# A change to a kernel

A Trainium2 kernel in raw Bass for eight cores. Each change is traced through the code before it is run; then its result is given, and at the end why.

## The inputs

From the reference program:

~~~python
kernel_name = 'mk_seq_postln_d1_jaxref_1024_c28d5e'
def setup_inputs(seed: int = 0):
    np.random.seed(seed)
    _w = jnp.asarray
    def _L0_attn_setup():
        import jax, jax.numpy as jnp
        import numpy as np
        DIM = 1024
        B, S = (4, 4096)
        key = jax.random.key(seed)
        ks = jax.random.split(key, 8)
        scale = 1.0 / np.sqrt(DIM)
        x = jax.random.normal(ks[0], (B, S, DIM), dtype=jnp.float32)
        Wk = jax.random.normal(ks[1], (DIM, DIM), dtype=jnp.float32) * scale
        Wv = jax.random.normal(ks[2], (DIM, DIM), dtype=jnp.float32) * scale
        Wr = jax.random.normal(ks[3], (DIM, DIM), dtype=jnp.float32) * scale
        Wo = jax.random.normal(ks[4], (DIM, DIM), dtype=jnp.float32) * scale
        time_decay = jax.random.normal(ks[5], (DIM,), dtype=jnp.float32) * 0.01 - 5.0
        time_first = jax.random.normal(ks[6], (DIM,), dtype=jnp.float32) * 0.01
        return {'x': x, 'Wk': Wk, 'Wv': Wv, 'Wr': Wr, 'Wo': Wo, 'time_decay': time_decay, 'time_first': time_first}
    _L0_attn_in = _L0_attn_setup()
    def _L0_ffn_setup():
        import jax, jax.numpy as jnp
        import numpy as np
        IN_F = 1024
        OUT_F = 1024
        N_EXPERTS = 8
        TOP_K = 2
        key = jax.random.key(seed)
        ks = jax.random.split(key, 5)
        scale_in = 1.0 / np.sqrt(IN_F)
        x = jax.random.normal(ks[0], (4, 2048, IN_F), dtype=jnp.float32)
        W_experts = jax.random.uniform(ks[1], (N_EXPERTS, OUT_F, IN_F), jnp.float32, -scale_in, scale_in)
        b_experts = jax.random.uniform(ks[2], (N_EXPERTS, OUT_F), jnp.float32, -scale_in, scale_in)
        W_router = jax.random.uniform(ks[3], (N_EXPERTS, IN_F), jnp.float32, -scale_in, scale_in)
        b_router = jax.random.uniform(ks[4], (N_EXPERTS,), jnp.float32, -scale_in, scale_in)
        return {'x': x, 'W_experts': W_experts, 'b_experts': b_experts, 'W_router': W_router, 'b_router': b_router}
    _L0_ffn_in = _L0_ffn_setup()
    _d = {
        "L0_attn_x": _L0_attn_in["x"],
        "L0_attn_Wk": _L0_attn_in["Wk"],
        "L0_attn_Wv": _L0_attn_in["Wv"],
        "L0_attn_Wr": _L0_attn_in["Wr"],
        "L0_attn_Wo": _L0_attn_in["Wo"],
        "L0_attn_time_decay": _L0_attn_in["time_decay"],
        "L0_attn_time_first": _L0_attn_in["time_first"],
        "L0_ffn_W_experts": _L0_ffn_in["W_experts"],
        "L0_ffn_b_experts": _L0_ffn_in["b_experts"],
        "L0_ffn_W_router": _L0_ffn_in["W_router"],
        "L0_ffn_b_router": _L0_ffn_in["b_router"],
    }
    _x0 = _d["L0_attn_x"]
    _d["L0_attn_x"] = jax.random.normal(jax.random.fold_in(jax.random.key(seed), 1), (8, 2048, 1024), dtype=_x0.dtype)
    del _x0
    return _d
~~~

## The kernel

This version passes the check below. Parts that the changes do not touch are left out, as marked.

~~~python
import numpy as np
import concourse.bass as bass
import concourse.mybir as mybir
from concourse.bass_utils import run_bass_kernel_spmd
from contextlib import ExitStack
F32 = mybir.dt.float32
BF16 = mybir.dt.bfloat16
I32 = mybir.dt.int32
AF = mybir.ActivationFunctionType
ALU = mybir.AluOpType
AX = mybir.AxisListType
T = 2048
D = 1024
DC = 8
NE = 8
NCH = 4
TT = 16
TA = 10
TB = TT - TA
# ... lines 20 to 25 stand in the diff
    nc = bass.Bass("TRN2", target_bir_lowering=False)
    xh = nc.dram_tensor("xh", [NCH, 4, 128, 1024], F32, kind="ExternalInput").ap()
    xt = nc.dram_tensor("xt", [T, D], F32, kind="ExternalInput").ap()
    wp = nc.dram_tensor("wp", [DC, 3, 128, 1024], F32, kind="ExternalInput").ap()
    wo = nc.dram_tensor("wo", [D, D], F32, kind="ExternalInput").ap()
    we = nc.dram_tensor("we", [NE, D, D], F32, kind="ExternalInput").ap()
    wrt = nc.dram_tensor("wrt", [128, DC * NE], F32, kind="ExternalInput").ap()
# ... lines 33 to 36 left out
    out = nc.dram_tensor("out", [T, D], F32, kind="ExternalOutput").ap()
    xs_d = nc.dram_tensor("xs_d", [NT * 128, D], BF16).ap()
    ys_d = nc.dram_tensor("ys_d", [NT * 128, D], BF16).ap()
    with ExitStack() as outer:
        def osb(name, shape, dt=F32, st=outer):
# ... lines 42 to 47 stand in the diff
        low_q = osb("low_q", [128, 128], BF16)
        sum_q = osb("sum_q", [128, 128], BF16)
        one24 = osb("one24", [128, 24], BF16)
        wrt_sb = osb("wrt_sb", [128, DC * NE], BF16)
        brt_sb = osb("brt_sb", [128, NE])
# ... lines 53 to 58 left out
        eidx = osb("eidx", [128, NE])
        kthr = osb("kthr", [128, 32])
        jidx = osb("jidx", [128, NT])
# ... lines 62 to 74 stand in the diff
        ohA, ohB = osb("ohA", [128, 16 * TA]), osb("ohB", [128, 16 * TB])
        rca, rcb = osb("rca", [128, 8 * TA]), osb("rcb", [128, 8 * TA])
        rcc = osb("rcc", [128, 16 * TA])
        rcd = osb("rcd", [128, 8 * TB])
        selb = osb("selb", [128, 8 * TA], BF16)
        incb = osb("incb", [128, 8 * TA], BF16)
        mx1, mx2 = osb("mx1", [128, TT]), osb("mx2", [128, TT])
# ... lines 82 to 87 left out
        te = osb("te", [1, NT], I32)
        slot = osb("slot", [128, 2 * TT], I32)
        gate = osb("gate", [128, 2 * TT])
        den = osb("den", [128, TT])
        gdA, gdB = osb("gdA", [128, 8 * TA], BF16), osb("gdB", [128, 8 * TB], BF16)
        with ExitStack() as ph0:
            iota_c = osb("iota_c", [128, 128], I32, ph0)
# ... lines 95 to 125 stand in the diff
        d_x = [None] + [sem(f"d_x{c}") for c in range(1, NCH)]
        d_w = [sem(f"d_w{i}") for i in range(24)]
        d_we = [sem(f"d_we{e}") for e in range(NE)]
        d_xr = [sem(f"d_xr{i}") for i in range(3)]
        d_zero = sem("d_zero")
# ... lines 131 to 139 stand in the diff
        pe_v, pe_k, pe_r = sem("pe_v"), sem("pe_k"), sem("pe_r")
# ... lines 141 to 150 stand in the diff
        def xcol(c, dc):
            o = 7 * 1024 + dc % 2 * 512
            return W[c % 2 * 4 + dc // 2][:, o:o + 512]
        def wcol(ec, kind, dc):
            n = ec * 3 + kind
# ... lines 156 to 162 stand in the diff
        def _(g):
            def xpiece(c, i, s):
# ... lines 165 to 169 left out
            def expert(e, dcs=range(DC)):
                for dc in dcs:
                    g.dma_start(out=W[dc][:, e * 1024:(e + 1) * 1024],
                                in_=we[e, dc * 128:(dc + 1) * 128, :]).then_inc(d_we[e], 16)
# ... lines 174 to 190 left out
            g.dma_start(out=wob[:].rearrange("p (dc o) -> p dc o", dc=DC),
                        in_=wo.rearrange("(dc p) o -> p dc o", p=128)).then_inc(d_wo, 16)
            g.dma_start(out=wrt_sb[:], in_=wrt[:, :]).then_inc(d_wrt, 16)
            g.wait_ge(pe_r, 8)
# ... lines 195 to 198 left out
            g.wait_ge(pe_r, 16)
            for i in range(4):
                xpiece(3, i, d_x[3])
            expert(2)
            expert(3)
            def scatter(tiles, s):
                for t in tiles:
                    for k in range(2):
                        g.indirect_dma_start(
# ... lines 208 to 250 stand in the diff
            def unit(c, ec, kinds=(0, 1, 2)):
                u = c * DC + ec
                for kind in kinds:
                    done = (pe_v, pe_k, pe_r)[kind]
                    n = 3 * u + kind
                    if c == 0:
                        t.wait_ge(d_w[ec * 3 + kind], 16)
                    if c and ec == 0 and kind == 0:
                        t.wait_ge(d_x[c], 64)
                    if n >= 4:
                        t.wait_ge((v_ev, kv_done, th_ev)[(n - 4) % 3], (n - 4) // 3 + 1)
                    for dc in range(DC):
                        if n == 0 and dc % 2 == 0:
                            t.wait_ge(d_x0[dc // 2], 16)
                        ins = t.matmul(psP[n % 4][:, :], wcol(ec, kind, dc), xcol(c, dc),
                                       start=(dc == 0), stop=(dc == DC - 1))
# ... lines 267 to 284 stand in the diff
                        ins = t.matmul(ps[:, h * 512:(h + 1) * 512],
                                       X1[:, i * 1024 + dc * 128:i * 1024 + (dc + 1) * 128],
# ... lines 287 to 330 stand in the diff
                        t.wait_ge(d_we[e], 16 * DC)
                    t.wait_ge(te_done, 1)
                if j == EARLY:
# ... lines 334 to 348 stand in the diff
                for v in (col, col + 512):
                    for dc in range(DC):
                        t.free_register(t.to_reg(v * 2 + (W0 + dc * 16384)))
                    t.free_register(t.to_reg(v * 2))
                t.free_register(t.to_reg(col + 512))
# ... lines 354 to 362 stand in the diff
                    src = (bass.AP(gdA, i, [[8 * TA, 128], [TA, 8]]) if i < TA
                           else bass.AP(gdB, i - TA, [[8 * TB, 128], [TB, 8]]))
                    ins = t.transpose(psT[0:8, k * 128:(k + 1) * 128], src, ident[:])
                ins.then_inc(pe_gt, 1)
            def bias(i):
                t.wait_ge(gT_ev, i // 8 + 1)
                if i == 0:
                    t.wait_ge(d_bex, 16)
                    t.wait_ge(slot_done, 2)
                else:
                    t.wait_ge(bia_done, i)
                for h, ps in ((0, psB), (1, psR)):
                    ins = t.matmul(ps[:, :], gT[:, i % 8 * 128:(i % 8 + 1) * 128], bexb[:, h * 512:(h + 1) * 512],
# ... lines 376 to 481 stand in the diff
            nstep = 0
            def step(ins):
                nonlocal nstep
                nstep += 1
                ins.then_inc(dve_step, 1)
                v.wait_ge(dve_step, nstep)
            def ts(o, i, s1, op0, s2=None, op1=None):
                if op1 is None:
                    return v.tensor_scalar(out=o, in0=i, scalar1=s1, scalar2=None, op0=op0)
                return v.tensor_scalar(out=o, in0=i, scalar1=s1, scalar2=s2, op0=op0, op1=op1)
            def tt(o, a, b, op):
                return v.tensor_tensor(out=o, in0=a, in1=b, op=op)
            def unit(c, ec):
# ... lines 495 to 497 left out
                v.wait_ge(pe_k, u + 1)
                if u:
                    v.wait_ge(attn_done, u)
                tt(kv[:], psP[(3 * u + 1) % 4][:, :], vb[b][:], ALU.mult).then_inc(kv_done, 1)
# ... lines 502 to 509 left out
                if c < NCH - 1:
                    v.tensor_copy(out=carry[:, ec:ec + 1], in_=st[:, 512:513])
                step(v.scalar_tensor_tensor(out=kv[:], in0=kv[:], scalar=eucol[:, ec:ec + 1],
                                            in1=st[:, 0:512], op0=ALU.mult, op1=ALU.add))
                v.wait_ge(th_ev, u + 1)
                v.scalar_tensor_tensor(
                    out=bass.AP(X1, c * 4096 + ec * 128, [[TT * 1024, 128], [1024, 4], [1, 128]]),
# ... lines 517 to 537 stand in the diff
                    return bass.AP(buf, o, [[buf.shape[1], 128], [nt, 8], [1, nt]])
                def te_(buf, o=0):
                    return bass.AP(buf, o, [[buf.shape[1], 128], [1, nt], [nt, 8]])
                def per_tile(buf):
                    return bass.AP(buf, grp * TA, [[buf.shape[1], 128], [0, 8], [1, nt]])
# ... lines 543 to 555 left out
            def top2(grp):
# ... lines 557 to 572 left out
                v.tensor_tensor_scan(out=incb[:, 0:n], data0=(segA, segB)[grp][:, 0:n], data1=selb[:, 0:n],
                                     initial=0.0, op0=ALU.mult, op1=ALU.add).then_inc(sel_done, 1)
            def slots(grp):
                nt, et, te_, per_tile, per_exp = views(grp)
# ... lines 577 to 583 stand in the diff
                    step(tt(cmpb[:, 0:256].rearrange("p (e k) -> p e k", e=8), cnt,
                            bass.AP(kthr, 0, [[32, 128], [0, 8], [1, 32]]), ALU.is_ge))
                    step(v.reduce_sum(out=bass.AP(segs, 0, [[32, 128], [1, 8], [24, 2]]),
                                      in_=cmpb[:, 0:256].rearrange("p (e g k) -> p e g k", e=8, g=2), axis=AX.X))
# ... lines 588 to 593 left out
                    src, lim, beg = rk, per_exp(segs), per_exp(cbeg)
                else:
# ... lines 596 to 607 left out
                    src, lim, beg = et(rcd), per_exp(segs, 24), per_exp(tsm)
# ... lines 609 to 613 left out
                ts(bass.AP(slot, grp * TA, [[2 * TT, 128], [TT, 2], [1, nt]]), both, 128.0,
                   ALU.mult).then_inc(slot_done, 1)
# ... lines 616 to 629 left out
                ts(te[:, js], tec[:, js], 1024.0, ALU.mult).then_inc(te_done, 1)
            def gates(grp):
                nt, et, te_, per_tile, per_exp = views(grp)
                lg, gd = ((lgA, gdA), (lgB, gdB))[grp]
                t0 = grp * TA
                own = slice(t0, t0 + nt)
                n = nt * 8
                tt(et(rca), et(lg), per_tile(mx1), ALU.subtract).then_inc(dl_done, 1)
                v.wait_ge(ex_done, grp + 1)
                step(v.reduce_sum(out=den[:, own], in_=te_(rcb), axis=AX.X))
                step(v.reciprocal(out=den[:, own], in_=den[:, own]))
                step(tt(et(rcb), et(rcb), per_tile(den), ALU.mult))
                both = pairs(grp, rcb)
                v.tensor_copy(out=bass.AP(gate, t0, [[2 * TT, 128], [TT, 2], [1, nt]]), in_=both)
                tt(gd[:, 0:n], rcc[:, 0:n], rcc[:, n:2 * n], ALU.add).then_inc(gate_done, 1)
            def bias(i):
                v.wait_ge(pe_bia, i + 1)
                if i == 0:
                    v.wait_ge(d_scA, 16 * 2 * TA)
                for h, ps in ((0, psB), (1, psR)):
                    o = i * 1024 + h * 512
# ... lines 651 to 671 stand in the diff
                ins.then_inc(dg_done, 1)
            v.memset(sum_q[:], 1.0 / 128)
            v.memset(one24[:], 1.0)
            v.memset(eps[:], EPS)
            v.memset(segA[:], 1.0)
            v.memset(segB[:], 1.0)
            v.memset(X1[:, 15 * 1024:16 * 1024], 0.0).then_inc(zero_done, 1)
# ... lines 679 to 684 left out
            ts(low_q[:], iota_c[:], 0.0, ALU.is_le, -1.0 / 128, ALU.mult).then_inc(consts_done, 1)
# ... lines 686 to 694 left out
            v.wait_ge(d_zero, 16)
            norm(8)
            norm(9)
            for ec in range(DC):
                unit(3, ec)
# ... lines 700 to 727 stand in the diff
            def step(ins):
                nonlocal nstep
                nstep += 1
                ins.then_inc(act_step, 1)
                s.wait_ge(act_step, nstep)
            s.preload_act_table_set("exp_and_others")
# ... lines 734 to 738 left out
            s.wait_ge(consts_done, 1)
            def vcopy(c, ec):
                u = c * DC + ec
                s.wait_ge(pe_v, u + 1)
                if u >= 2:
                    s.wait_ge(kv_done, u - 1)
                s.activation(out=vb[u % 2][:], in_=psP[3 * u % 4][:, :], func=AF.Copy,
                             scale=0.5).then_inc(v_ev, 1)
            def rgate(c, ec):
                u = c * DC + ec
                s.wait_ge(pe_r, u + 1)
                if u >= 2:
# ... lines 751 to 793 stand in the diff
                s.wait_ge(dl_done, grp + 1)
                s.activation(out=rcb[:, 0:n], in_=rca[:, 0:n], func=AF.Exp).then_inc(ex_done, 1)
            def gtc(b):
                s.wait_ge(pe_gt, b + 1)
                s.copy(out=gT[:], in_=psT[0:8, :]).then_inc(gT_ev, 1)
# ... lines 799 to 886 stand in the diff
                    sy.wait_ge(d_scA, 16 * 2 * TA)
# ... lines 888 to 904 stand in the diff
           L0_attn_time_decay, L0_attn_time_first,
           L0_ffn_W_experts, L0_ffn_b_experts, L0_ffn_W_router, L0_ffn_b_router):
    global _NC_CACHE
    B = L0_attn_x.shape[0]
    assert L0_attn_x.shape == (8, T, D)
# ... lines 910 to 935 left out
~~~

## The check

Each version is built for the chip and then run in the instruction-level simulator with its race detector on. The run must end, and the outputs must be finite and agree with the reference within bounds. A version can fail by a data race, a semaphore race, a deadlock, NaN or inf, wrong values, a read of memory that it has not written, or a refusal by the build. The simulator fills memory that was never written with NaN and refuses most reads of bytes that still belong to an earlier tile.

## Change 1, to the kernel above

~~~diff
--- before.py
+++ after.py
@@ -20,6 +20,7 @@
 EARLY = 13
 NT = 39
 ATILES = 27
+TD = 8
 EPS = 1e-5
 W0 = 16512
 def build_nc():
@@ -42,6 +43,9 @@
             return st.enter_context(nc.sbuf_tensor(name, shape, dt))
         def sem(name):
             return outer.enter_context(nc.semaphore(name))
+        with ExitStack() as end:
+            zt = [osb(f"zt{i}", [128, 1024], F32, end) for i in range(TT - TD)]
+            gt = [[osb(f"gt{i}_{k}", [128, 1024], BF16, end) for k in range(2)] for i in range(TB)]
         W = [osb(f"W{dc}", [128, NE * 1024], BF16) for dc in range(DC)]
         X1 = osb("X1", [128, TT * 1024], BF16)
         ident = osb("ident", [128, 128], BF16)
@@ -62,13 +66,12 @@
         segA = osb("segA", [128, 8 * TA], BF16)
         segB = osb("segB", [128, 8 * TB], BF16)
         bns = osb("bns", [128, 24])
-        mv = osb("mv", [128, 4])
+        mv1, mv2 = osb("mv1", [128, 2 * TT]), osb("mv2", [128, 2 * TT])
         rs1 = osb("rs1", [128, TT])
         nm1 = osb("nm1", [128, TT])
         rs2 = osb("rs2", [128, TT])
         nm2 = osb("nm2", [128, TT])
-        var1, neg1 = osb("var1", [128, TT]), osb("neg1", [128, TT])
-        var2, neg2 = osb("var2", [128, TT]), osb("neg2", [128, TT])
+        neg1, neg2 = osb("neg1", [128, TT]), osb("neg2", [128, TT])
         lnv = osb("lnv", [128, 2 * TT])
         eps = osb("eps", [128, 1])
         lgA, lgB = osb("lgA", [128, 8 * TA]), osb("lgB", [128, 8 * TB])
@@ -95,31 +98,35 @@
             cmpA = osb("cmpA", [128, 32 * 8], BF16, ph0)
         ph1 = outer.enter_context(ExitStack())
         kv = osb("kv", [128, 512], F32, ph1)
-        st = osb("st", [128, 513], F32, ph1)
         vb = [osb(f"vb{i}", [128, 512], BF16, ph1) for i in range(2)]
         th = [osb(f"th{i}", [128, 512], F32, ph1) for i in range(2)]
+        st = osb("st", [128, 513], F32, ph1)
         xr = [osb(f"xr{i}", [128, 1024], F32, ph1) for i in range(3)]
         x1T = osb("x1T", [128, 1024], BF16, ph1)
         wob = osb("wob", [128, DC * 1024], BF16, ph1)
         ph1.close()
-        xs = [osb(f"xs{i}", [128, 1024], BF16) for i in range(3)]
         xsT = [osb(f"xsT{i}", [128, 1024], BF16) for i in range(2)]
+        with ExitStack() as ph3:
+            x1Tb = [osb(f"x1Tb{i}", [128, 1024], BF16, ph3) for i in range(2)]
+        gT = osb("gT", [NE, 1024], BF16)
+        bexb = osb("bexb", [NE, D], BF16)
+        xsT.append(osb("xsT2", [128, 1024], BF16))
         yb = [osb(f"yb{i}", [128, 1024], BF16) for i in range(3)]
-        g1b = [osb(f"g1b{i}", [128, 1024], BF16) for i in range(2)]
-        g2b = [osb(f"g2b{i}", [128, 1024], BF16) for i in range(2)]
-        bexb = osb("bexb", [NE, D], BF16)
-        gT = osb("gT", [NE, 1024], BF16)
+        g1b = [osb(f"g1b{i}", [128, 1024], BF16) for i in range(3)]
+        g2b = [osb(f"g2b{i}", [128, 1024], BF16) for i in range(3)]
         with ExitStack() as ph2:
             cmpB = osb("cmpB", [128, 26 * 24], BF16, ph2)
         z = [osb(f"z{i}", [128, 1024]) for i in range(3)]
+        def x1T_of(i):
+            return x1Tb[i - 13] if i in (13, 14) else x1T
         psR = outer.enter_context(nc.psum_tensor("psR", [128, 512], F32))
+        psY = outer.enter_context(nc.psum_tensor("psY", [128, 1024], F32))
         with ExitStack() as q1:
             psT = q1.enter_context(nc.psum_tensor("psT", [128, 1024], BF16))
-            psY = q1.enter_context(nc.psum_tensor("psY", [128, 1024], F32))
-            psP = [q1.enter_context(nc.psum_tensor(f"psP{i}", [128, 512], F32)) for i in range(4)]
         psB = outer.enter_context(nc.psum_tensor("psB", [128, 512], F32))
-        psX = [outer.enter_context(nc.psum_tensor(f"psX{i}", [128, 1024], BF16)) for i in range(2)]
-        pr = [outer.enter_context(nc.psum_tensor(f"pr{i}", [128, 1024], F32)) for i in range(2)]
+        with ExitStack() as q2:
+            psP = [q2.enter_context(nc.psum_tensor(f"psP{i}", [128, 512], F32)) for i in range(4)]
+        pr = [outer.enter_context(nc.psum_tensor(f"pr{i}", [128, 1024], F32)) for i in range(2)] + [psY]
         d_small = sem("d_small")
         d_wrt, d_bex, d_wo = sem("d_wrt"), sem("d_bex"), sem("d_wo")
         d_x0 = [sem(f"d_x0_{i}") for i in range(4)]
@@ -131,9 +138,12 @@
         d_scA, d_scB = sem("d_scA"), sem("d_scB")
         d_xs = [sem(f"d_xs{i}") for i in range(3)]
         d_ys = [sem(f"d_ys{i}") for i in range(3)]
-        d_g1 = [sem(f"d_g1_{i}") for i in range(2)]
-        d_g2 = [sem(f"d_g2_{i}") for i in range(2)]
+        d_g1 = [sem(f"d_g1_{i}") for i in range(3)]
+        d_g2 = [sem(f"d_g2_{i}") for i in range(3)]
+        d_gt = [sem(f"d_gt{i}") for i in range(TB)]
+        d_x1T = [sem(f"d_x1T{i}") for i in range(3)]
         d_out = [sem(f"d_out{i}") for i in range(3)]
+        d_outt = sem("d_outt")
         zero_done = sem("zero_done")
         iota_done, consts_done = sem("iota_done"), sem("consts_done")
         lam_done, decay_done = sem("lam_done"), sem("decay_done")
@@ -141,10 +151,10 @@
         v_ev, kv_done, th_ev, attn_done = sem("v_ev"), sem("kv_done"), sem("th_ev"), sem("attn_done")
         dve_step, act_step = sem("dve_step"), sem("act_step")
         pe_y, y_done, ln_done, x1_done = sem("pe_y"), sem("y_done"), sem("ln_done"), sem("x1_done")
-        pe_tp, x1T_ev, pe_rt = sem("pe_tp"), sem("x1T_ev"), sem("pe_rt")
+        pe_rt = sem("pe_rt")
         sel_done, pe_rank, slot_done, te_done = sem("sel_done"), sem("pe_rank"), sem("slot_done"), sem("te_done")
         dl_done, ex_done, gate_done = sem("dl_done"), sem("ex_done"), sem("gate_done")
-        pe_ft, xsT_ev, pe_fm, yb_ev = sem("pe_ft"), sem("xsT_ev"), sem("pe_fm"), sem("yb_ev")
+        pe_fm, yb_ev = sem("pe_fm"), sem("yb_ev")
         pe_gt, gT_ev, pe_bia, bia_done = sem("pe_gt"), sem("gT_ev"), sem("pe_bia"), sem("bia_done")
         dg_done, pe_sum = sem("dg_done"), sem("pe_sum")
         z1_done, z_done, ln2_done, o_done = sem("z1_done"), sem("z_done"), sem("ln2_done"), sem("o_done")
@@ -156,7 +166,7 @@
             o = (4 + n // 8) * 1024 + dc * 128
             return W[n % 8][:, o:o + 128]
         def dcol_of(i, k):
-            o = (i - TA) * 1024 + k * 128
+            o = ((i - TD) * 2 + k) * 128
             return X1[:, o:o + 128]
         block = outer.enter_context(nc.Block())
         @block.gpsimd
@@ -208,43 +218,44 @@
                             out=xs_d,
                             out_offset=bass.IndirectOffsetOnAxis(ap=slot[:, k * TT + t:k * TT + t + 1], axis=0),
                             in_=X1[:, t * 1024:(t + 1) * 1024], in_offset=None).then_inc(s, 16)
+            def over_block(n):
+                g.wait_ge((pe_v, pe_k, pe_r)[n % 3], 24 + n // 3 + 1)
+                expert(4 + n // 8, (n % 8,))
             g.wait_ge(pe_r, 24)
             expert(7, range(4))
-            g.wait_ge(pe_k, 27)
-            expert(4)
+            for n in range(15):
+                over_block(n)
             g.wait_ge(d_zero, 16)
             g.wait_ge(slot_done, 1)
             g.wait_ge(x1_done, TA)
             scatter(range(0, 4), d_scA)
-            g.wait_ge(pe_v, 30)
-            expert(5)
-            scatter(range(4, 7), d_scA)
-            g.wait_ge(pe_k, 31)
-            expert(6, range(4))
-            scatter(range(7, TA), d_scA)
+            for n in range(15, 24):
+                over_block(n)
             g.wait_ge(pe_r, 32)
-            expert(6, range(4, 8))
             expert(7, range(4, 8))
+            scatter(range(4, TA), d_scA)
             g.wait_ge(slot_done, 2)
             g.wait_ge(x1_done, TT)
             scatter(range(TA, TT), d_scB)
+            g.wait_ge(pe_rt, TT)
             g.dma_start(out=bexb[:], in_=bex[:, :]).then_inc(d_bex, 16)
-            for t in range(TT):
-                if t == 0:
-                    for i in range(3):
-                        g.wait_ge(d_ys[i], 16 * len(range(i, ATILES, 3)))
-                if t == TA:
-                    for i in range(3):
-                        g.wait_ge(d_ys[i], 16 * len(range(i, NT, 3)))
-                if t - 2 >= TA:
-                    g.wait_ge(pe_sum, t - 1 - TA)
-                elif t >= 2:
-                    g.wait_ge(z_done, t - 1)
-                for k, (dst, s) in enumerate(((g1b, d_g1), (g2b, d_g2))):
-                    g.indirect_dma_start(
-                        out=dst[t % 2][:], out_offset=None, in_=ys_d[0:(ATILES if t < TA else NT) * 128, :],
-                        in_offset=bass.IndirectOffsetOnAxis(ap=slot[:, k * TT + t:k * TT + t + 1], axis=0)
-                    ).then_inc(s[t % 2], 16)
+            def gather(t, k, dst, s):
+                g.indirect_dma_start(
+                    out=dst[:], out_offset=None, in_=ys_d[0:(ATILES if t < TA else NT) * 128, :],
+                    in_offset=bass.IndirectOffsetOnAxis(ap=slot[:, k * TT + t:k * TT + t + 1], axis=0)
+                ).then_inc(s, 16)
+            for i in range(3):
+                g.wait_ge(d_ys[i], 16 * len(range(i, ATILES, 3)))
+            for t in range(TA):
+                if t >= 3:
+                    g.wait_ge(z_done, t - 2)
+                gather(t, 0, g1b[t % 3], d_g1[t % 3])
+                gather(t, 1, g2b[t % 3], d_g2[t % 3])
+            for i in range(3):
+                g.wait_ge(d_ys[i], 16 * len(range(i, NT, 3)))
+            for t in range(TA, TT):
+                gather(t, 0, gt[t - TA][0], d_gt[t - TA])
+                gather(t, 1, gt[t - TA][1], d_gt[t - TA])
         @block.tensor
         def _(t):
             te_reg = t.alloc_register("te_reg")
@@ -267,18 +278,15 @@
                     ins.then_inc(done, 1)
             def omm(i):
                 c = i // 4
-                ps = psY if i < 13 else pr[(i - 13) % 2]
+                ps = pr[i - 13] if i in (13, 14) else psY
                 if i == 0:
                     t.wait_ge(d_wo, 16)
-                if i < 13:
-                    if i:
-                        t.wait_ge(y_done, i)
-                elif i < 15:
+                if i in (13, 14):
                     t.wait_ge(v_ev, 32)
                     t.wait_ge(kv_done, 32)
                     t.wait_ge(th_ev, 32)
-                else:
-                    t.wait_ge(y_done, 14)
+                elif i:
+                    t.wait_ge(y_done, min(i, 13))
                 for dc in range(DC):
                     t.wait_ge(attn_done, c * DC + dc + 1)
                     for h in range(2):
@@ -287,44 +295,25 @@
                                        wob[:, dc * 1024 + h * 512:dc * 1024 + (h + 1) * 512],
                                        start=(dc == 0), stop=(dc == DC - 1))
                 ins.then_inc(pe_y, 1)
-            def otr(i):
-                t.wait_ge(x1_done, i + 1)
-                if i == 0:
-                    t.wait_ge(consts_done, 1)
-                else:
-                    t.wait_ge(x1T_ev, i)
-                for dc in range(DC):
-                    ins = t.transpose(psT[:, dc * 128:(dc + 1) * 128],
-                                      X1[:, i * 1024 + dc * 128:i * 1024 + (dc + 1) * 128], ident[:])
-                ins.then_inc(pe_tp, 1)
             def ort(i):
-                t.wait_ge(x1T_ev, i + 1)
+                t.wait_ge(d_x1T[i % 3], 16 * (i // 3 + 1))
                 if i == 0:
                     t.wait_ge(d_wrt, 16)
                 if i == TA:
                     t.wait_ge(slot_done, 1)
                 for dc in range(DC):
-                    ins = t.matmul(psR[:, i * 8:(i + 1) * 8], x1T[:, dc * 128:(dc + 1) * 128],
+                    ins = t.matmul(psR[:, i * 8:(i + 1) * 8], x1T_of(i)[:, dc * 128:(dc + 1) * 128],
                                    wrt_sb[:, dc * 8:(dc + 1) * 8], start=(dc == 0), stop=(dc == DC - 1))
                 ins.then_inc(pe_rt, 1)
             def rank(grp):
                 nt = (TA, TB)[grp]
                 n, o = nt * 8, 128
                 t.wait_ge(sel_done, grp + 1)
+                t.wait_ge(consts_done, 1)
                 t.matmul(psR[:, o:o + n], low_q[:], selb[:, 0:n], start=True, stop=False)
                 t.matmul(psR[:, o:o + n], sum_q[:], incb[:, 0:n], start=False, stop=True)
                 t.matmul(psR[:, 256:264], sum_q[:], bass.AP(incb, nt - 1, [[8 * TA, 128], [nt, 8]]),
                          start=True, stop=True).then_inc(pe_rank, 1)
-            def ftr(j):
-                t.wait_ge(d_xs[j % 3], 16 * (j // 3 + 1))
-                if j < 2:
-                    t.wait_ge(y_done, 13)
-                else:
-                    t.wait_ge(xsT_ev, j - 1)
-                for dc in range(DC):
-                    ins = t.transpose(psX[j % 2][:, dc * 128:(dc + 1) * 128],
-                                      xs[j % 3][:, dc * 128:(dc + 1) * 128], ident[:])
-                ins.then_inc(pe_ft, 1)
             def fmm(j):
                 if j == 0:
                     for e in range(NE):
@@ -334,15 +323,15 @@
                     t.wait_ge(te_done, 2)
                 t.load(te_reg, te[0:1, j:j + 1])
                 col = t.snap(te_reg, min_val=0, max_val=7 * 1024)
-                t.wait_ge(xsT_ev, j + 1)
-                if j < 2:
-                    t.wait_ge(y_done, 15 + j)
+                t.wait_ge(d_xs[j % 3], 16 * (j // 3 + 1))
+                if j < 3:
+                    t.wait_ge(y_done, 14 + j)
                 else:
-                    t.wait_ge(yb_ev, j - 1)
-                ps = pr[(j + 1) % 2]
+                    t.wait_ge(yb_ev, j - 2)
+                ps = pr[j % 3]
                 for dc in range(DC):
                     for h in range(2):
-                        ins = t.matmul(ps[:, h * 512:(h + 1) * 512], xsT[j % 2][:, dc * 128:(dc + 1) * 128],
+                        ins = t.matmul(ps[:, h * 512:(h + 1) * 512], xsT[j % 3][:, dc * 128:(dc + 1) * 128],
                                        W[dc][:, bass.ds(col + 512 if h else col, 512)],
                                        start=(dc == 0), stop=(dc == DC - 1))
                 ins.then_inc(pe_fm, 1)
@@ -354,9 +343,7 @@
                 t.free_register(t.to_reg(col))
             def gtr(b):
                 t.wait_ge(gate_done, b + 1)
-                if b == 0:
-                    t.wait_ge(x1T_ev, TT)
-                else:
+                if b:
                     t.wait_ge(bia_done, 8)
                 for k in range(8):
                     i = b * 8 + k
@@ -376,106 +363,69 @@
                                    start=True, stop=True)
                 ins.then_inc(pe_bia, 1)
             def total(i):
-                t.wait_ge(dg_done, i - TA + 1)
+                n = i - TD
+                t.wait_ge(dg_done, n + 1)
                 t.wait_ge(gT_ev, 2)
-                if i < TA + 2:
-                    t.wait_ge(yb_ev, NT - 1 + i - TA)
+                if n < 3:
+                    t.wait_ge(yb_ev, NT - 2 + n)
                 else:
-                    t.wait_ge(o_done, i - 1)
-                ps = pr[i % 2]
+                    t.wait_ge(o_done, i - 2)
+                ps = pr[n % 3]
                 for h in range(2):
                     hs = slice(h * 512, (h + 1) * 512)
                     t.matmul(ps[:, hs], ident[:], X1[:, i * 1024 + h * 512:i * 1024 + (h + 1) * 512],
                              start=True, stop=False)
                     t.matmul(ps[:, hs], gT[:, i % 8 * 128:(i % 8 + 1) * 128], bexb[:, hs], start=False, stop=False)
-                t.wait_ge(d_g1[i % 2], 16 * (i // 2 + 1))
-                for h in range(2):
-                    hs = slice(h * 512, (h + 1) * 512)
-                    t.matmul(ps[:, hs], dcol_of(i, 0), g1b[i % 2][:, hs], start=False, stop=False)
-                t.wait_ge(d_g2[i % 2], 16 * (i // 2 + 1))
-                for h in range(2):
-                    hs = slice(h * 512, (h + 1) * 512)
-                    ins = t.matmul(ps[:, hs], dcol_of(i, 1), g2b[i % 2][:, hs], start=False, stop=True)
+                if i < TA:
+                    t.wait_ge(d_g1[i % 3], 16 * (i // 3 + 1))
+                    t.wait_ge(d_g2[i % 3], 16 * (i // 3 + 1))
+                    rows = (g1b[i % 3], g2b[i % 3])
+                else:
+                    t.wait_ge(d_gt[i - TA], 32)
+                    rows = gt[i - TA]
+                for k in range(2):
+                    for h in range(2):
+                        hs = slice(h * 512, (h + 1) * 512)
+                        ins = t.matmul(ps[:, hs], dcol_of(i, k), rows[k][:, hs], start=False, stop=(k == 1))
                 ins.then_inc(pe_sum, 1)
             for ec in range(DC):
                 unit(0, ec)
-            for ec in range(DC):
-                unit(1, ec)
-                if ec % 2:
-                    i = ec // 2
-                    if i >= 2:
-                        ort(i - 2)
-                    if i >= 1:
-                        otr(i - 1)
-                    omm(i)
-            unit(2, 0)
-            ort(2)
-            otr(3)
-            unit(2, 1)
-            ort(3)
-            omm(4)
-            for ec in range(2, DC):
-                unit(2, ec)
-                if ec % 2:
-                    i = 4 + ec // 2
-                    if i >= 6:
-                        ort(i - 2)
-                    otr(i - 1)
-                    omm(i)
-            ort(6)
+            for c in (1, 2):
+                for ec in range(DC):
+                    unit(c, ec)
+                    if ec % 2:
+                        i = c * 4 - 4 + ec // 2
+                        omm(i)
+                        if i:
+                            ort(i - 1)
             omm(8)
             omm(9)
-            unit(3, 0, (0,))
-            otr(7)
-            unit(3, 0, (1, 2))
+            unit(3, 0)
             ort(7)
-            otr(8)
             unit(3, 1)
             ort(8)
-            otr(9)
             unit(3, 2)
             ort(9)
             unit(3, 3)
+            unit(3, 4)
             rank(0)
-            unit(3, 4)
-            omm(10)
-            unit(3, 5)
-            omm(11)
-            unit(3, 6)
-            otr(10)
-            unit(3, 7)
-            ort(10)
-            otr(11)
-            omm(12)
-            ort(11)
-            omm(13)
-            otr(12)
-            omm(14)
-            ort(12)
-            otr(13)
-            omm(15)
-            ort(13)
-            otr(14)
-            ftr(0)
-            ftr(1)
+            for ec in range(5, DC):
+                unit(3, ec)
+            for i in range(10, 16):
+                omm(i)
+                if i >= 13:
+                    ort(i - 3)
             for j in range(NT):
                 fmm(j)
-                if j == 0:
-                    ort(14)
-                    otr(15)
-                if j == 1:
-                    ort(15)
+                if j < 3:
+                    ort(13 + j)
                 if j == 4:
                     rank(1)
-                if j in (11, 20):
-                    gtr((j - 11) // 9)
-                if 12 <= j < 20:
+                if j in (11, 21):
+                    gtr((j - 11) // 10)
+                if 12 <= j < 12 + TD:
                     bias(j - 12)
-                if 21 <= j < 21 + TA - 8:
-                    bias(j - 13)
-                if j + 2 < NT:
-                    ftr(j + 2)
-            for i in range(TA, TT):
+            for i in range(TD, TT):
                 total(i)
         @block.vector
         def _(v):
@@ -517,21 +467,20 @@
                     in0=th[b][:].rearrange("p (i t) -> p i t", i=4), scalar=1.0,
                     in1=kv[:].rearrange("p (i t) -> p i t", i=4),
                     op0=ALU.add, op1=ALU.mult).then_inc(attn_done, 1)
-            def moments(src, k, var, neg, done):
+            def moments(src, k, mv, neg, done):
                 b = k % 2
                 v.bn_stats(out=bns[:, b * 12:b * 12 + 6], in_=src[:, 0:512])
                 step(v.bn_stats(out=bns[:, b * 12 + 6:b * 12 + 12], in_=src[:, 512:1024]))
-                step(v.bn_aggr(out=mv[:, b * 2:b * 2 + 2], in_=bns[:, b * 12:b * 12 + 12]))
-                v.tensor_copy(out=var[:, k:k + 1], in_=mv[:, b * 2 + 1:b * 2 + 2])
-                ts(neg[:, k:k + 1], mv[:, b * 2:b * 2 + 1], -1.0, ALU.mult).then_inc(done, 1)
+                step(v.bn_aggr(out=mv[:, 2 * k:2 * k + 2], in_=bns[:, b * 12:b * 12 + 12]))
+                ts(neg[:, k:k + 1], mv[:, 2 * k:2 * k + 1], -1.0, ALU.mult).then_inc(done, 1)
             def norm(i):
-                ps = psY if i < 13 else pr[(i - 13) % 2]
+                ps = pr[i - 13] if i in (13, 14) else psY
                 y = xr[i % 3]
                 v.wait_ge(pe_y, i + 1)
                 v.wait_ge(d_xr[i % 3], 16 * (i // 3 + 1))
                 tt(y[:], ps[:, :], y[:], ALU.add).then_inc(y_done, 1)
                 v.wait_ge(y_done, i + 1)
-                moments(y, i, var1, neg1, ln_done)
+                moments(y, i, mv1, neg1, ln_done)
             def views(grp):
                 nt = (TA, TB)[grp]
                 def et(buf, o=0):
@@ -577,7 +526,7 @@
                 n = nt * 8
                 cmpb = (cmpA, cmpB)[grp]
                 v.wait_ge(pe_rank, grp + 1)
-                v.wait_ge(attn_done, (28, 32)[grp])
+                v.wait_ge(attn_done, (29, 32)[grp])
                 rk = bass.AP(psR, 128, [[512, 128], [nt, 8], [1, nt]])
                 cnt = bass.AP(psR, 256, [[512, 128], [1, 8], [0, 32]])
                 if grp == 0:
@@ -651,21 +600,21 @@
                     ins = tt(X1[:, o:o + 512], ps[:, :], X1[:, o:o + 512], ALU.add)
                 ins.then_inc(bia_done, 1)
             def combine(i):
-                zt = z[i % 3]
+                zi = z[i % 3]
                 if i >= 3:
                     v.wait_ge(d_out[i % 3], 16 * (i // 3))
                 if i == 0:
-                    v.wait_ge(bia_done, TA)
-                v.wait_ge(d_g1[i % 2], 16 * (i // 2 + 1))
-                v.scalar_tensor_tensor(out=zt[:], in0=g1b[i % 2][:], scalar=gate[:, i:i + 1],
+                    v.wait_ge(bia_done, TD)
+                v.wait_ge(d_g1[i % 3], 16 * (i // 3 + 1))
+                v.scalar_tensor_tensor(out=zi[:], in0=g1b[i % 3][:], scalar=gate[:, i:i + 1],
                                        in1=X1[:, i * 1024:(i + 1) * 1024],
                                        op0=ALU.mult, op1=ALU.add).then_inc(z1_done, 1)
                 v.wait_ge(z1_done, i + 1)
-                v.wait_ge(d_g2[i % 2], 16 * (i // 2 + 1))
-                v.scalar_tensor_tensor(out=zt[:], in0=g2b[i % 2][:], scalar=gate[:, TT + i:TT + i + 1], in1=zt[:],
+                v.wait_ge(d_g2[i % 3], 16 * (i // 3 + 1))
+                v.scalar_tensor_tensor(out=zi[:], in0=g2b[i % 3][:], scalar=gate[:, TT + i:TT + i + 1], in1=zi[:],
                                        op0=ALU.mult, op1=ALU.add).then_inc(z_done, 1)
                 v.wait_ge(z_done, i + 1)
-                moments(zt, i, var2, neg2, ln2_done)
+                moments(zi, i, mv2, neg2, ln2_done)
             def diagonals(i):
                 for k in range(2):
                     ins = ts(dcol_of(i, k), ident[:], gate[:, k * TT + i:k * TT + i + 1], ALU.mult)
@@ -700,28 +649,25 @@
                 if ec == 2:
                     v.wait_ge(pe_rt, TA)
                     top2(0)
-                if ec == 3:
+                if ec == 4:
                     slots(0)
-                if ec == 4:
-                    norm(10)
-                if ec == 5:
-                    norm(11)
-            for i in range(12, 16):
+            for i in range(10, 16):
                 norm(i)
-            gates(0)
             v.wait_ge(pe_rt, TT)
             top2(1)
             slots(1)
+            gates(0)
             gates(1)
-            for i in range(TA):
+            for i in range(TD):
                 bias(i)
-            for i in range(TA):
+            for i in range(TD):
                 combine(i)
-            for i in range(TA, TT):
-                diagonals(i)
-            for i in range(TA, TT):
-                v.wait_ge(pe_sum, i - TA + 1)
-                moments(pr[i % 2], i, var2, neg2, ln2_done)
+                if i == 3:
+                    for k in range(TD, TT):
+                        diagonals(k)
+            for i in range(TD, TT):
+                v.wait_ge(pe_sum, i - TD + 1)
+                moments(pr[(i - TD) % 3], i, mv2, neg2, ln2_done)
         @block.scalar
         def _(s):
             nstep = 0
@@ -751,43 +697,33 @@
                     s.wait_ge(attn_done, u - 1)
                 s.activation(out=th[u % 2][:], in_=psP[(3 * u + 2) % 4][:, :], func=AF.Tanh,
                              scale=0.5).then_inc(th_ev, 1)
-            def scale_shift(i, var, neg, rs, nm, lc):
-                step(s.activation(out=lnv[:, lc + i:lc + i + 1], in_=var[:, i:i + 1], func=AF.Ln, bias=eps[:, 0:1]))
+            def scale_shift(i, mv, neg, rs, nm, lc):
+                step(s.activation(out=lnv[:, lc + i:lc + i + 1], in_=mv[:, 2 * i + 1:2 * i + 2], func=AF.Ln, bias=eps[:, 0:1]))
                 step(s.activation(out=rs[:, i:i + 1], in_=lnv[:, lc + i:lc + i + 1], func=AF.Exp, scale=-0.5))
                 step(s.activation(out=nm[:, i:i + 1], in_=neg[:, i:i + 1], func=AF.Identity, scale=rs[:, i:i + 1]))
             def apply(i):
                 s.wait_ge(ln_done, i + 1)
-                scale_shift(i, var1, neg1, rs1, nm1, 0)
+                scale_shift(i, mv1, neg1, rs1, nm1, 0)
                 s.activation(out=X1[:, i * 1024:(i + 1) * 1024], in_=xr[i % 3][:], func=AF.Identity,
                              scale=rs1[:, i:i + 1], bias=nm1[:, i:i + 1]).then_inc(x1_done, 1)
-            def x1t(i):
-                s.wait_ge(pe_tp, i + 1)
-                if i:
-                    s.wait_ge(pe_rt, i)
-                s.copy(out=x1T[:], in_=psT[:, :]).then_inc(x1T_ev, 1)
-            def xst(j):
-                s.wait_ge(pe_ft, j + 1)
-                if j >= 2:
-                    s.wait_ge(pe_fm, j - 1)
-                else:
-                    s.wait_ge(attn_done, 32)
-                s.copy(out=xsT[j % 2][:], in_=psX[j % 2][:, :]).then_inc(xsT_ev, 1)
             def ysb(j):
                 s.wait_ge(pe_fm, j + 1)
+                if j == 0:
+                    s.wait_ge(x1_done, TT)
                 if j >= 3:
                     s.wait_ge(d_ys[j % 3], 16 * (j // 3))
-                s.copy(out=yb[j % 3][:], in_=pr[(j + 1) % 2][:, :]).then_inc(yb_ev, 1)
+                s.copy(out=yb[j % 3][:], in_=pr[j % 3][:, :]).then_inc(yb_ev, 1)
             def store(i):
                 s.wait_ge(o_done, i + 1)
                 s.dma_start(out=out[i * 128:(i + 1) * 128, :], in_=z[i % 3][:]).then_inc(d_out[i % 3], 16)
             def final(i):
                 s.wait_ge(ln2_done, i + 1)
-                scale_shift(i, var2, neg2, rs2, nm2, TT)
-                if i >= TA:
-                    s.wait_ge(d_out[i % 3], 16 * (i // 3))
-                s.activation(out=z[i % 3][:], in_=z[i % 3][:] if i < TA else pr[i % 2][:, :], func=AF.Identity,
+                scale_shift(i, mv2, neg2, rs2, nm2, TT)
+                dst = z[i % 3] if i < TD else zt[i - TD]
+                src = z[i % 3] if i < TD else pr[(i - TD) % 3]
+                s.activation(out=dst[:], in_=src[:, :], func=AF.Identity,
                              scale=rs2[:, i:i + 1], bias=nm2[:, i:i + 1]).then_inc(o_done, 1)
-                if i:
+                if 1 <= i <= TD:
                     store(i - 1)
             def ex(grp):
                 n = (TA, TB)[grp] * 8
@@ -799,88 +735,62 @@
             for ec in range(DC):
                 vcopy(0, ec)
                 rgate(0, ec)
+            def applied(*tiles):
+                s.preload_act_table_set("natural_log_exp_and_others")
+                for i in tiles:
+                    apply(i)
+                s.preload_act_table_set("exp_and_others")
             for ec in range(DC):
                 vcopy(1, ec)
-                if ec in (4, 6):
-                    x1t(ec // 2 - 2)
                 if ec in (2, 4, 6):
-                    s.preload_act_table_set("natural_log_exp_and_others")
-                    apply(ec // 2 - 1)
-                    s.preload_act_table_set("exp_and_others")
+                    applied(ec // 2 - 1)
+                if ec == 5:
+                    s.wait_ge(zero_done, 1)
+                    s.dma_start(out=xs_d[EARLY * 128:NT * 128, :].rearrange("(j p) d -> p j d", p=128),
+                                in_=bass.AP(X1, 15 * 1024, [[TT * 1024, 128], [0, NT - EARLY], [1, 1024]])
+                                ).then_inc(d_zero, 16)
                 rgate(1, ec)
-            s.wait_ge(zero_done, 1)
-            s.dma_start(out=xs_d[EARLY * 128:NT * 128, :].rearrange("(j p) d -> p j d", p=128),
-                        in_=bass.AP(X1, 15 * 1024, [[TT * 1024, 128], [0, NT - EARLY], [1, 1024]])
-                        ).then_inc(d_zero, 16)
             for ec in range(DC):
                 vcopy(2, ec)
-                if ec in (0, 1):
-                    x1t(2 + ec)
-                if ec in (4, 6):
-                    x1t(2 + ec // 2)
                 if ec % 2 == 0:
-                    s.preload_act_table_set("natural_log_exp_and_others")
-                    apply(3 + ec // 2)
-                    s.preload_act_table_set("exp_and_others")
+                    applied(3 + ec // 2)
                 rgate(2, ec)
-            x1t(6)
-            s.preload_act_table_set("natural_log_exp_and_others")
-            apply(7)
-            apply(8)
+            applied(7, 8)
             vcopy(3, 0)
-            x1t(7)
-            apply(9)
-            s.preload_act_table_set("exp_and_others")
+            applied(9)
             rgate(3, 0)
             for ec in range(1, DC):
                 vcopy(3, ec)
-                if ec in (1, 2):
-                    x1t(7 + ec)
-                if ec in (5, 6):
-                    s.preload_act_table_set("natural_log_exp_and_others")
-                    apply(5 + ec)
-                    s.preload_act_table_set("exp_and_others")
-                if ec == 7:
-                    x1t(10)
                 rgate(3, ec)
-            x1t(11)
             s.preload_act_table_set("natural_log_exp_and_others")
-            apply(12)
-            apply(13)
-            x1t(12)
-            apply(14)
-            x1t(13)
-            apply(15)
-            x1t(14)
-            xst(0)
-            xst(1)
+            for i in range(10, 16):
+                apply(i)
             nf = 0
             for j in range(NT):
                 ysb(j)
-                if j == 0:
-                    x1t(15)
+                if j == 7:
                     ex(0)
-                if j == 8:
                     ex(1)
-                if j in (11, 20):
-                    gtc((j - 11) // 9)
-                if j + 2 < NT:
-                    xst(j + 2)
-                if j in (31, 32, 33, 35, 36, 37):
+                if j in (11, 21):
+                    gtc((j - 11) // 10)
+                if j in (31, 32, 33, 35, 36, 38):
                     final(nf)
                     nf += 1
             for i in range(nf, TT):
                 final(i)
-            store(TT - 1)
         @block.sync
         def _(sy):
             sy.dma_start(out=td_sb[:], in_=td[:, :]).then_inc(d_small, 16)
             sy.dma_start(out=tf_sb[:], in_=tf[:, :]).then_inc(d_small, 16)
             sy.dma_start(out=brt_sb[:], in_=brt[:, :]).then_inc(d_small, 16)
-            for i in range(TT):
-                if i >= 3:
-                    sy.wait_ge(x1_done, i - 2)
-                sy.dma_start(out=xr[i % 3][:], in_=xt[i * 128:(i + 1) * 128, :]).then_inc(d_xr[i % 3], 16)
+            def turn(i):
+                sy.wait_ge(x1_done, i + 1)
+                if i in (13, 14):
+                    sy.wait_ge(attn_done, 32)
+                elif i:
+                    sy.wait_ge(pe_rt, min(i, 13))
+                sy.dma_start_transpose(out=x1T_of(i)[:].rearrange("p (dc n) -> p dc n", dc=DC),
+                                       in_=X1[:, i * 1024:(i + 1) * 1024]).then_inc(d_x1T[i % 3], 16)
             def load(j):
                 if j == 0:
                     sy.wait_ge(attn_done, 32)
@@ -888,17 +798,31 @@
                 if j == EARLY:
                     sy.wait_ge(d_scB, 16 * 2 * TB)
                 if j >= 3:
-                    sy.wait_ge(pe_ft, j - 2)
-                sy.dma_start(out=xs[j % 3][:], in_=xs_d[j * 128:(j + 1) * 128, :]).then_inc(d_xs[j % 3], 16)
+                    sy.wait_ge(pe_fm, j - 2)
+                sy.dma_start_transpose(out=xsT[j % 3][:].rearrange("p (dc n) -> p dc n", dc=DC),
+                                       in_=xs_d[j * 128:(j + 1) * 128, :]).then_inc(d_xs[j % 3], 16)
+            for i in range(TT):
+                if i >= 3:
+                    sy.wait_ge(x1_done, i - 2)
+                sy.dma_start(out=xr[i % 3][:], in_=xt[i * 128:(i + 1) * 128, :]).then_inc(d_xr[i % 3], 16)
+                if i >= 3:
+                    turn(i - 3)
+            turn(13)
             for j in range(3):
                 load(j)
+            turn(14)
+            turn(15)
             for j in range(NT):
                 sy.wait_ge(yb_ev, j + 1)
                 sy.dma_start(out=ys_d[j * 128:(j + 1) * 128, :], in_=yb[j % 3][:]).then_inc(d_ys[j % 3], 16)
                 if j + 3 < NT:
                     load(j + 3)
+            for i in range(TD, TT):
+                sy.wait_ge(o_done, i + 1)
+                sy.dma_start(out=out[i * 128:(i + 1) * 128, :], in_=zt[i - TD][:]).then_inc(d_outt, 16)
             for i in range(3):
-                sy.wait_ge(d_out[i], 16 * len(range(i, TT, 3)))
+                sy.wait_ge(d_out[i], 16 * len(range(i, TD, 3)))
+            sy.wait_ge(d_outt, 16 * (TT - TD))
     return nc
 _NC_CACHE = None
 def kernel(L0_attn_x, L0_attn_Wk, L0_attn_Wv, L0_attn_Wr, L0_attn_Wo,
~~~

### Trace

1. Hunks in order.
- `TD = 8`; `zt` (8 x 4096 B) and `gt` (12 x 2048 B) in a stack closed before `W`.
- `mv` becomes `mv1`/`mv2`; `var1`/`var2` go.
- `st` moves behind `th`; the later arena is reordered: `x1Tb`, three `xsT`, `g1b` and `g2b`, no `xs`.
- PSUM: `psY` stays and becomes `pr[2]`; `psB` lies over `psT`, `pr[0..1]` over `psP`; `psX` goes.
- Semaphores `d_gt`, `d_x1T`, `d_outt`; `pe_tp`, `x1T_ev`, `pe_ft`, `xsT_ev` go.
- `dcol_of` starts at `TD`.
- GpSimd: `over_block`, new gathers. PE: `otr`/`ftr` removed, new waits. Vector: `gates(0)` after `slots(1)`, diagonals inside `combine`. Scalar: copies removed, `final` to `zt`. Sync: DMA transposes `turn` and `load`, stores of `zt`.

2. `end`: is `W` overwritten while in use? zt0-3 cover W[0], zt4-7 W[1], `gt` (24 KiB) covers W[2] and half of W[3]. `W` starts where it did, so `W0` holds. `gt` is gathered after `d_ys` at `16 * len(range(i, NT, 3))`, meaning all 39 stores, each behind `yb_ev`, behind `pe_fm`. `final(8)` runs after `ysb(38)`, which waits `pe_fm` 39. No expert read is left.

3. Arena, offsets from `kv`. First: kv 0-2048, vb to 4096, th to 8192, st to about 10244, xr about 12 KiB more, then x1T, and wob to about 40.9 KB. Second: xsT0/1 0-4096, x1Tb 4096-8192 with gT and bexb over them, xsT2 8192-10240, yb to 16384, g1b to 22528, g2b to 28672, then z (and cmpB) to 40960.
- xsT over kv, vb, st: `load(0)` waits `attn_done` 32, the last reader of all three.
- x1Tb over th: `turn(13)` waits `attn_done` 32.
- gT over x1Tb0: `gtc(0)` follows `pe_gt` 1, incremented behind ort(15) on PE, whose matmuls complete in order by the Trainium skill's TensorE page.
- bexb: `g.wait_ge(pe_rt, TT)`.
- yb over xr: `s.wait_ge(x1_done, TT)`.
- g1b/g2b over xr, x1T, wob: the first gather has 27 stores behind it.
- cmpB over wob follows `pe_rt` 16, hence omm(15).
- cmpA sits at bytes 512-1024, inside kv: `slots(0)` moved to ec 4 and waits `attn_done` 29, exactly that unit.

4. Space: second-phase bytes are 40960 both before and after, ph1 is unchanged, and `end` lies under W. Small tensors grow by 240 - 128 = 112 B. Several small tensors are left out, so the total cannot be formed.

5. PSUM: psR 0, psY 1-2, psT/psB 3, psP/pr 4-7. Does psT meet psB? gtr(0) at j=11; bias(0) waits `gT_ev` 1, after scalar's read. Biases run at j=12..19, eight of them; gtr(1) at 21 waits `bia_done` 8. Closed, and the gT rewrite with it.
omm(13), omm(14) write pr over psP after 32 of each evacuation. omm(15) takes psY with `min(15, 13)` = 13, so norm(12) has read it.
fmm(0,1,2) wait `y_done` 14, 15, 16, the holders of pr[0], pr[1], psY. fmm(j) waits `yb_ev` j-2, hence ysb(j-3).
total n=0: `yb_ev` 37 covers j=36 on pr[0]; n=1 gives 38, n=2 gives 39; total(11) waits `o_done` 9, which is final(8). Each matches.

6. x1T: turn(12) waits `pe_rt` 12; turn(15) waits 13, so ort(12), the last user of that buffer, is done. On `d_x1T[1]`, turn(10) and turn(13): turn(12) earlier on the queue waited `pe_rt` 12, so ort(10) consumed the former. No two in flight share a count. All transposes issue from SP, so the skill's two-stream corruption warning is not met. Dtype is bf16, destination SBUF, 128 partitions. The 32-byte destination alignment rests on allocator padding (st is 2052 B), which the printed lines do not settle.

7. Deadlock around turn: xr[14] follows turn(10), needing `pe_rt` 10, ort(9) after unit(3,2). xr[15] follows turn(11): ort(10), after omm(13), which waits no `y_done`. turn(12) needs ort(11), after omm(14). omm(15) waits `y_done` 13, available. ort(13) stands after fmm(0), which needs loads 0-2; these precede only turn(14) and turn(15) and need scatter A. ort(15) needs turn(15), before sync's store loop, while fmm(0..2) need no store. rank(1) at j=4 leads to slots(1), then gates; scalar blocks at j=7 in `ex` while rank(1) is already issued. No cycle.

8. `over_block(n)`: `wcol` puts block n in W[n%8] at (4+n//8)*1024, and the load goes there after the kind's count 25+n//3. n=0: `pe_v` 25; n=14: `pe_r` 29; n=23: `pe_r` 32. Right block each time. Experts 4-6 get eight loads, so `d_we` reaches 128. expert(7, 0-3) replaces chunk-2 columns after `pe_r` 24; 4-7 after 32.

9. Removed `otr(0)` held `consts_done`; `rank` now waits it. `gates(0)` after `slots(1)`: lgA, mx1 and ohA are per group, rca is rewritten first. gates(1) writes rca only after `ex_done` 1. The `pairs` body is left out; its result feeds the next copy. gtr(0) and gtr(1) still wait gates 1 and 2.

10. Gathers: t=9 into buffer 0 waits `z_done` 7, so combine(6) is done. total(8) waits `d_g1[2]` 48 and total(9) `d_g1[0]` 64: tiles 2,5,8 and 0,3,6,9. Can z stall? combine(5) waits store(2), issued in final(3) at j=35, before final(5) at 38. Diagonals occupy X1 tiles 0-1 (16 x 128 columns), written after combine(3); combines 0 and 1 have read them, scatter A was awaited by bias(0), and turn(0), turn(1) lie behind PE's orts. Tiles 8-15 receive the bias in `total`.

11. mv: bn_aggr is awaited by `step` before `neg` increments `done`, so scalar's variance read is ordered. Stores: final(1..8) issue store(0..7), sync the other eight; `d_outt` reaches 128.

12. Forecast: nothing fails on the printed lines. The riskiest access is the gathers into `gt` over W, closed by the full `d_ys` waits; next is the transpose's legality and layout, where only builder behaviour remains open. A pass is expected.

Verdict before the run: it passes the check (chance of passing: 75 in 100).

### Result

The version passed the check. It also gave the right result on a Trainium2 chip.

## Why change 1 passed

A near version failed with a semaphore race:

~~~text
SemaphoreRace: PE (I-1745) waits for semaphore $167 d_x1T >= 208, which can be met by SP (I-5886) (incremented it to 208) and also by SP (I-5889) (incremented it to 224): on hardware the wait may pass after either.
~~~

From that version to this one:

~~~diff
--- before.py
+++ after.py
@@ -142,5 +142,5 @@
         d_g2 = [sem(f"d_g2_{i}") for i in range(3)]
         d_gt = [sem(f"d_gt{i}") for i in range(TB)]
-        d_x1T = sem("d_x1T")
+        d_x1T = [sem(f"d_x1T{i}") for i in range(3)]
         d_out = [sem(f"d_out{i}") for i in range(3)]
         d_outt = sem("d_outt")
@@ -297,5 +297,5 @@
                 ins.then_inc(pe_y, 1)
             def ort(i):
-                t.wait_ge(d_x1T, 16 * (i + 1))
+                t.wait_ge(d_x1T[i % 3], 16 * (i // 3 + 1))
                 if i == 0:
                     t.wait_ge(d_wrt, 16)
@@ -791,5 +791,5 @@
                     sy.wait_ge(pe_rt, min(i, 13))
                 sy.dma_start_transpose(out=x1T_of(i)[:].rearrange("p (dc n) -> p dc n", dc=DC),
-                                       in_=X1[:, i * 1024:(i + 1) * 1024]).then_inc(d_x1T, 16)
+                                       in_=X1[:, i * 1024:(i + 1) * 1024]).then_inc(d_x1T[i % 3], 16)
             def load(j):
                 if j == 0:
~~~

The easiest place to break was the count between `turn` and `ort`. Up to tile 12 each transpose waits for the preceding `ort`. `turn(13)` waits only `x1_done` and `attn_done` 32, because it writes its own buffer, so `turn(12)` and `turn(13)` can be in flight together.

In the near version both raised one `d_x1T`. The message's wait for 208 is 16 * 13, which `16 * (i + 1)` gives for `ort(12)` alone; in queue order the increments to 208 and 224 are those of `turn(12)` and `turn(13)`. The Trainium skill's DMA page gives the rule: a DMA's 16 increments come from engines that finish independently, so two DMAs in flight on one semaphore can fill each other's count. `ort(12)` could then read an `x1T` that has not fully landed.

Here `then_inc(d_x1T[i % 3], 16)` separates them. `turn(12)` takes slot 0 to 80, `turn(13)` slot 1 to 80, `turn(14)` slot 2 to 80. `turn(15)` reuses slot 0, but `sy.wait_ge(pe_rt, min(i, 13))` holds it until `ort(12)` is done. Slots 1 and 2 are safe because `turn(12)`, earlier on the queue, waited `pe_rt` 12, so `ort(10)` and `ort(11)` had consumed their counts.

The trace in hindsight. The forecast was right. Step 6 decided it: it traced `d_x1T[1]` through `turn(10)` and `turn(13)`, and the reuse by `turn(15)`. It did not say outright that `turn(12)` and `turn(13)` overlap, the pair that raced in the near version, though its per-slot count covers them.

One remark in step 7 is too broad: it says that `fmm(0)` needs loads 0-2, but `fmm(0)` waits only for `d_xs[0]`, so load 0 alone; its finding of no cycle stands. The recounts agree: 40960 bytes in the second phase, 112 bytes of growth, `yb_ev` 37 for `total(8)`, `d_we` 128.

The result settles the doubts in step 6 over transpose alignment, and in step 12 over its legality and layout; the chip run gave right values. Step 4 left the space total open, and the build settles it. Step 9 rested on the left-out `pairs` body.

To carry over. When DMA loads move to a few rotating buffers, list which of them can be in flight at once and check that no two that are waited for one by one, rather than by their total, share a semaphore, unless an earlier wait shows the previous count was already reached.
